# A change to a kernel

A Trainium2 kernel in raw Bass. Each change is traced through the code before it is run; then its result is given, and at the end why.

## The reference

~~~python
import numpy as np
import jax
import jax.numpy as jnp
def _softmax(x, axis=-1):
    return jax.nn.softmax(x, axis=axis)
def _gelu(x):
    return jax.nn.gelu(x, approximate=True)
def _silu(x):
    return jax.nn.silu(x)
def _sigmoid(x):
    return jax.nn.sigmoid(x)
def _layernorm(x, axis=-1, eps=1e-5):
    m = jnp.mean(x, axis=axis, keepdims=True)
    v = jnp.var(x, axis=axis, keepdims=True)
    return (x - m) / jnp.sqrt(v + eps)
def _scatter_add(tgt, idx, src, axis=0):
    return tgt.at[idx].add(src)
def _segment_sum(src, seg, n):
    return jax.ops.segment_sum(src, seg, n)
kernel_name = 'mk_conv_seq_d2_conv_nchw512_610ad9'
def setup_inputs(seed: int = 0):
    np.random.seed(seed)
    _w = jnp.asarray
    def _rec_inputs():
        import jax
        import jax.numpy as jnp
        _gk = jax.random.key(seed)
        x = -0.0002928 + 1 * jax.random.normal(jax.random.fold_in(_gk, 1), (8, 512, 32, 32), jnp.float32)
        return x
    x = _rec_inputs()
    def _L0_conv_setup():
        import jax, jax.numpy as jnp
        import numpy as np
        import math
        B, C, H, W = (8, 512, 32, 32)
        NUM_HEADS = 8
        GROUP = 32
        EPS = 1e-05
        def group_norm(x, w, b):
            Bx, Cx, Hx, Wx = x.shape
            xg = x.reshape(Bx, GROUP, Cx // GROUP, Hx, Wx)
            mean = xg.mean(axis=(2, 3, 4), keepdims=True)
            var = xg.var(axis=(2, 3, 4), keepdims=True)
            xg = (xg - mean) * jax.lax.rsqrt(var + EPS)
            x = xg.reshape(Bx, Cx, Hx, Wx)
            return x * w[None, :, None, None] + b[None, :, None, None]
        key = jax.random.key(seed)
        k1, k2, k3 = jax.random.split(key, 3)
        x = jax.random.normal(k1, (B, C, H, W), dtype=jnp.float32)
        norm_w = jnp.ones((C,), dtype=jnp.float32)
        norm_b = jnp.zeros((C,), dtype=jnp.float32)
        qkv_w = jax.random.normal(k2, (3 * C, C), dtype=jnp.float32) * (1.0 / math.sqrt(C))
        proj_w = jax.random.normal(k3, (C, C), dtype=jnp.float32) * (1.0 / math.sqrt(C))
        proj_b = jnp.zeros((C,), dtype=jnp.float32)
        return {'x': x, 'norm_w': norm_w, 'norm_b': norm_b, 'qkv_w': qkv_w, 'proj_w': proj_w, 'proj_b': proj_b}
    _L0_conv_all = _L0_conv_setup()
    _L0_conv_in = {k: v for k, v in _L0_conv_all.items() if k in ('norm_w', 'norm_b', 'qkv_w', 'proj_w', 'proj_b', )}
    del _L0_conv_all
    def _L1_conv_setup():
        import jax, jax.numpy as jnp
        import numpy as np
        B, C, H, W = (4, 512, 64, 64)
        RED = 8
        D = C // RED
        key = jax.random.key(seed)
        k0, k1, k2, k3, k4, k5 = jax.random.split(key, 6)
        x = jax.random.normal(k0, (B, C, H, W), dtype=jnp.float32)
        Wq = jax.random.normal(k1, (D, C), dtype=jnp.float32) * 0.02
        bq = jax.random.normal(k2, (D,), dtype=jnp.float32) * 0.02
        Wv = jax.random.normal(k3, (C, C), dtype=jnp.float32) * 0.02
        bv = jax.random.normal(k4, (C,), dtype=jnp.float32) * 0.02
        gamma = jax.random.normal(k5, (1,), dtype=jnp.float32) * 0.1
        return {'x': x, 'Wq': Wq, 'bq': bq, 'Wv': Wv, 'bv': bv, 'gamma': gamma}
    _L1_conv_all = _L1_conv_setup()
    _L1_conv_in = {k: v for k, v in _L1_conv_all.items() if k in ('Wq', 'bq', 'Wv', 'bv', 'gamma', )}
    del _L1_conv_all
    return {
        "x": x,
        "L0_conv_norm_w": _L0_conv_in["norm_w"],
        "L0_conv_norm_b": _L0_conv_in["norm_b"],
        "L0_conv_qkv_w": _L0_conv_in["qkv_w"],
        "L0_conv_proj_w": _L0_conv_in["proj_w"],
        "L0_conv_proj_b": _L0_conv_in["proj_b"],
        "L1_conv_Wq": _L1_conv_in["Wq"],
        "L1_conv_bq": _L1_conv_in["bq"],
        "L1_conv_Wv": _L1_conv_in["Wv"],
        "L1_conv_bv": _L1_conv_in["bv"],
        "L1_conv_gamma": _L1_conv_in["gamma"],
    }
def reference(x, L0_conv_norm_w, L0_conv_norm_b, L0_conv_qkv_w, L0_conv_proj_w, L0_conv_proj_b, L1_conv_Wq, L1_conv_bq, L1_conv_Wv, L1_conv_bv, L1_conv_gamma):
    import jax
    import jax.numpy as jnp
    def _L0_conv_ref(x, norm_w, norm_b, qkv_w, proj_w, proj_b):
        import jax, jax.numpy as jnp
        import numpy as np
        import math
        B, C, H, W = (8, 512, 32, 32)
        NUM_HEADS = 8
        GROUP = 32
        EPS = 1e-05
        def group_norm(x, w, b):
            Bx, Cx, Hx, Wx = x.shape
            xg = x.reshape(Bx, GROUP, Cx // GROUP, Hx, Wx)
            mean = xg.mean(axis=(2, 3, 4), keepdims=True)
            var = xg.var(axis=(2, 3, 4), keepdims=True)
            xg = (xg - mean) * jax.lax.rsqrt(var + EPS)
            x = xg.reshape(Bx, Cx, Hx, Wx)
            return x * w[None, :, None, None] + b[None, :, None, None]
        Bx, Cx, Hx, Wx = x.shape
        N = Hx * Wx
        head_dim = Cx // NUM_HEADS
        xn = group_norm(x, norm_w, norm_b)
        qkv = jnp.einsum('bchw,oc->bohw', xn, qkv_w)
        qkv = qkv.reshape(Bx * NUM_HEADS, 3 * head_dim, N)
        q, k, v = jnp.split(qkv, 3, axis=1)
        scale = 1.0 / math.sqrt(math.sqrt(head_dim))
        attn = jnp.einsum('bct,bcs->bts', q * scale, k * scale)
        attn = jax.nn.softmax(attn, axis=-1)
        h = jnp.einsum('bts,bcs->bct', attn, v)
        h = h.reshape(Bx, Cx, Hx, Wx)
        h = jnp.einsum('bchw,oc->bohw', h, proj_w) + proj_b[None, :, None, None]
        return h + x
    def _L1_conv_ref(x, Wq, bq, Wv, bv, gamma):
        import jax, jax.numpy as jnp
        import numpy as np
        B, C, H, W = (4, 512, 64, 64)
        RED = 8
        D = C // RED
        b, c, h, w = x.shape
        n = h * w
        xf = x.reshape(b, c, n)
        q = jnp.einsum('dc,bcn->bnd', Wq, xf) + bq
        k = jnp.einsum('dc,bcn->bdn', Wq, xf) + bq[:, None]
        energy = jnp.einsum('bnd,bdm->bnm', q, k)
        attention = jax.nn.softmax(energy, axis=-1)
        v = jnp.einsum('ec,bcn->ben', Wv, xf) + bv[:, None]
        out = jnp.einsum('bcj,bij->bci', v, attention)
        out = gamma[0] * out.reshape(b, c, h, w) + x
        return out
    def _gn(v, G=32, eps=1e-5):
        B_, C_, H_, W_ = v.shape
        g = v.reshape(B_, G, C_ // G, H_, W_)
        m = jnp.mean(g, axis=(2, 3, 4), keepdims=True)
        s = jnp.var(g, axis=(2, 3, 4), keepdims=True)
        return ((g - m) / jnp.sqrt(s + eps)).reshape(v.shape)
    def _ln_c(v, eps=1e-6):
        m = jnp.mean(v, axis=1, keepdims=True)
        s = jnp.var(v, axis=1, keepdims=True)
        return (v - m) / jnp.sqrt(s + eps)
    def _ln_t(v, eps=1e-5):
        m = jnp.mean(v, axis=-1, keepdims=True)
        s = jnp.var(v, axis=-1, keepdims=True)
        return (v - m) / jnp.sqrt(s + eps)
    def _to_tokens(v):
        B_, C_, H_, W_ = v.shape
        return v.reshape(B_, C_, H_ * W_).transpose(0, 2, 1)
    def _from_tokens(t, like):
        B_, C_, H_, W_ = like.shape
        return t.transpose(0, 2, 1).reshape(B_, C_, H_, W_)
    x = _L0_conv_ref(x, L0_conv_norm_w, L0_conv_norm_b, L0_conv_qkv_w, L0_conv_proj_w, L0_conv_proj_b)
    x = _L1_conv_ref(x, L1_conv_Wq, L1_conv_bq, L1_conv_Wv, L1_conv_bv, L1_conv_gamma)
    return x
_drawn_inputs = setup_inputs
def setup_inputs(seed=0):
    import zlib
    import numpy as np
    out = dict(_drawn_inputs(seed))
    spreads = {'L0_conv_norm_w': (1.0, 0.2), 'L0_conv_norm_b': (0.0, 0.1), 'L0_conv_proj_b': (0.0, 0.1)}
    factors = {'L1_conv_Wq': 8.0, 'L1_conv_bq': 8.0, 'L1_conv_bv': 45.906}
    for name, (base, spread) in spreads.items():
        noise = np.random.default_rng([zlib.crc32(name.encode()), seed]).standard_normal(out[name].shape)
        drawn = base * np.exp(spread * noise) if base else spread * noise
        out[name] = jnp.asarray(drawn.astype(out[name].dtype))
    for name, factor in factors.items():
        out[name] = (out[name] * factor).astype(out[name].dtype)
    return out
~~~

## The kernel

This version passes the check below. Parts that the changes do not touch are left out, as marked.

~~~python
from contextlib import ExitStack
import numpy as np
import concourse.bass as bass
from concourse import mybir
B, C, N = 8, 512, 1024
P = 128
KT = C // P
ST = N // P
QT = ST // 2
HEADS = 8
D = C // HEADS
HALF = 512
NH = N // HALF
GROUPS = 32
EPS = 1e-5
SCALE = float(D) ** -0.5
F32 = mybir.dt.float32
F32R = mybir.dt.float32r
ALU = mybir.AluOpType
ACT = mybir.ActivationFunctionType
AX_X = mybir.AxisListType.X
S = ("s0", "s1")
MISC = ("m0", "m1")
LAST = HEADS - 1
TILES = HEADS * ST + NH * ST
MAX_AHEAD = 11
PROLOGUE = (
# ... lines 28 to 31 left out
FIRST_PROLOGUE = PROLOGUE[2:4] + PROLOGUE[0:2] + PROLOGUE[4:]
# ... lines 33 to 38 left out
STATS_AT = {0: (0, 1, 2), 1: (3, 4, 5), 2: (6, 7)}
MEAN_AT, VAR_AT = 3, 4
NORM_Y = {6: (0, 1), 7: (2, 3)}
NORM_HI = {6: (0,), 7: (1, 2), 8: (3,)}
NORM_LO = {7: (0,), 10: (1,), 11: (2,), 12: (3,)}
RESIDUAL_AT = {1: (0, 1), 2: (2, 3)}
INVERT1_AT = ST + 1
OUTPUT_AT = {ST + 2: 0, ST + 3: 1, ST + 4: 2, ST + 5: 3}
OUT_ORDER = (2, 3, 0, 1)
FIRST_PIECES = 4
PIECES = tuple(slice(i * P, (i + 1) * P) for i in range(FIRST_PIECES)) + (slice(HALF, 3 * N // 4), slice(3 * N // 4, N))
PROJECT_AT = {
# ... lines 51 to 53 left out
LAST_PROJECT = PROJECT_AT[6, 4]
TAIL = (
# ... lines 56 to 58 left out
WHOLE = ((0, 1), (1, 1))
def units(h, j):
    first = second = None
    if h + 2 < HEADS:
        first = {0: ("qk", h + 2, 0, 3), 4: ("qk", h + 2, 1, 3)}.get(j)
        second = {1: ("qk", h + 2, 1, 0), 2: ("qk", h + 2, 1, 1), 3: ("qk", h + 2, 1, 2)}.get(j)
    if h + 3 < HEADS and j >= 5:
        second = ("qk", h + 3, 0, j - 5)
    if (h, j) in PROJECT_AT:
        what = PROJECT_AT[h, j]
        first, second = (*what, 0), (*what, 1)
    return first, second
def max_of(h, j):
    i = h * ST + j + MAX_AHEAD
    return divmod(i, ST) if i < HEADS * ST else None
def max_uses(h, t):
    if h == HEADS:
        return (("acc", ("max", h, t)),) if t % 2 else tuple((MISC[n], ("max", h, t, n)) for n in range(NH))
    if (h == 0 and t in (5, 7)) or (h, t) == (1, 1):
        return tuple((MISC[n], ("max", h, t, n)) for n in range(NH))
    if h == 0 or (h, t) in ((1, 0), (1, 2)):
        return (("acc", ("max", h, t)),)
    return tuple(("m1", ("max", h, t, n)) for n in range(NH))
OUT_PAIRS = ("m0", "m1", "s0", "s1")
def place(what):
    kind = what[0]
    if kind in ("v", "v1"):
        return S[what[1] % 2]
    if kind == "s":
        return S[what[2] % 2]
    if kind == "qk":
        return MISC[what[2]] if what[1] < 2 else "m0"
    if kind == "g":
        return MISC[what[1]]
    return {"pv": "acc", "proj": "m0", "den": "s1"}.get(kind) or OUT_PAIRS[what[1]]
def psum_uses():
    uses = {n: [] for n in (*S, "acc", *MISC)}
    def add(what):
        if what[0] == "max":
            for pair, w in max_uses(what[1], what[2]):
                uses[pair].append(w)
        else:
            uses[place(what)].append(what)
    for what in PROLOGUE:
        if what[0] not in ("vb", "row"):
# ... lines 104 to 119 left out
    for what in LAYER1:
        if what[0] not in ("v1b", "s1"):
# ... lines 122 to 127 left out
USES = psum_uses()
START_LINKS = 5
DVE_LINKS = 12
def pair_of(what):
    return next(pair for pair in USES if what in USES[pair])
def filling(im, what, pair=None):
    pair = pair or pair_of(what)
    signalled = [w for w in USES[pair] if w[0] != "pv" and (w[0], pair) != ("o", "acc")]
    return im * len(signalled) + signalled.index(what) + 1
def use(im, what, pair=None, done=0):
    pair = pair or pair_of(what)
    return 1 + im * len(USES[pair]) + USES[pair].index(what) + done
def slot_of(h):
    return 0 if h == HEADS else h % 3
def set_of(p):
    return p
def attention_kernel(nc, x, wqk, wv, wv1, wp, wq1, pb, norm_w, norm_b, bv1, bq1, gamma, group, ident, out):
    with ExitStack() as ctx:
        def sb(name, shape, dt=F32):
            return ctx.enter_context(nc.sbuf_tensor(name, shape, dt))
        def sem(name):
            return ctx.enter_context(nc.semaphore(name))
        qk_hl = nc.dram_tensor("qk_hl", [HEADS + 1, P, 2, KT * P], F32, kind="Internal").ap()
        v_hl = nc.dram_tensor("v_hl", [P, 2, KT * C], F32, kind="Internal").ap()
        v1_hl = nc.dram_tensor("v1_hl", [P, 2, KT * C], F32, kind="Internal").ap()
        p_hl = nc.dram_tensor("p_hl", [KT, P, 2, C], F32, kind="Internal").ap()
        rden_row = nc.dram_tensor("rden_row", [2, N], F32, kind="Internal").ap()
        v_size = ST * (HEADS // 2) * 3 * D
        v_shape = [P, v_size + D]
        with ExitStack() as shared:
            hh_f, hl_f = (shared.enter_context(nc.sbuf_tensor(n, [P, N], F32)) for n in ("hh_f", "hl_f"))
            wv_f = shared.enter_context(nc.sbuf_tensor("wv_f", [P, 2, KT, C], F32))
            vl_f = shared.enter_context(nc.sbuf_tensor("vl_f", v_shape, F32))
            x_in = shared.enter_context(nc.sbuf_tensor("x_in", [P, KT, N], F32))
# ... lines 162 to 168 left out
        xh = sb("xh", [P, KT, N], F32R)
        xl = sb("xl", [P, KT, N], F32R)
        w_p_0 = sb("w_p", [P, 2, C], F32R)
        w_p_2 = sb("w_p2", [P, 2, C], F32R)
        w_qk = [sb(f"w_qk{i}", [P, 2, KT, P], F32R) for i in range(2)]
        k_hl = [sb(f"k_hl{i}", [P, N], F32R)[:] for i in range(2)]
        q_hh = [sb(f"q_hh{i}", [P, N], F32R)[:] for i in range(2)]
        q_lm = [sb(f"q_lm{i}", [P, N], F32R)[:] for i in range(2)]
        k_h1 = [sb(f"k_h1{i}", [P, N], F32R) for i in range(2)]
        eh = [sb(f"eh{i}", [P, N], F32R) for i in range(2)]
        el = [sb(f"el{i}", [P, N], F32R) for i in range(2)]
        hf = sb("hf", [P, N])
# ... lines 181 to 189 left out
        bq_c, gamma_c = scal[:, 0:1], scal[:, 1:2]
# ... lines 191 to 194 left out
        bank = {n: ctx.enter_context(nc.psum_tensor(f"ps_{n}", [P, N], F32)) for n in ("s0", "s1", "acc", "misc")}
# ... lines 196 to 199 left out
        wqk_out, wv_out, w2_out = sem("wqk_out"), sem("wv_out"), sem("w2_out")
# ... lines 201 to 205 left out
        tail_scaled, tail_hi, tail_lo, tail_end_lo = (
            sem(n) for n in ("tail_scaled", "tail_hi", "tail_lo", "tail_end_lo")
        )
        v_hi, mid_hi, mid_lo = sem("v_hi"), sem("mid_hi"), sem("mid_lo")
        wqk_loaded = [sem(f"wqk_loaded{i}") for i in range(2)]
        wv_loaded, wp_loaded, wp_kept, wp1_read = sem("wv_loaded"), sem("wp_loaded"), sem("wp_kept"), sem("wp1_read")
        k_hi, q_hi, q_dup = sem("k_hi"), sem("q_hi"), sem("q_dup")
        qk_twin = [sem(f"qk_twin{i}") for i in range(2)]
        e_hi, e_full, hi_done, pv_done = sem("e_hi"), sem("e_full"), sem("hi_done"), sem("pv_done")
        h_hi, h_lo, h_scaled = sem("h_hi"), sem("h_lo"), sem("h_scaled")
        den_spread, rden_ready, rden_out, rden_back = (
            sem(n) for n in ("den_spread", "rden_ready", "rden_out", "rden_back")
        )
        t1_filled, t1_drained = sem("t1_filled"), sem("t1_drained")
        residual, o_scaled = sem("residual"), sem("o_scaled")
        out_ready, out_done, dve_step = sem("out_ready"), sem("out_done"), sem("dve_step")
        def half(n):
            return slice(n * HALF, (n + 1) * HALF)
        def rows_of(h):
            return slice(D * (h % 2), D * (h % 2) + D)
        def misc(pair):
            return bank["misc"][:, half(MISC.index(pair))]
        def out_bank(m, n):
            pair = OUT_PAIRS[m]
            return misc(pair) if pair in MISC else bank[pair][:, half(n)]
        def head_v(tile, h, j):
            start = (j * (HEADS // 2) + h // 2) * 3 * D + (h % 2) * D
            return tile[:, start : start + P]
        def heads_v(tile, j):
            return tile[:, 0:v_size].rearrange("p (j a c d) -> p j a c d", j=ST, a=HEADS // 2, c=3)[:, j, :, 0:3:2, :]
        def v1_start(j, m):
            return (j * KT + m) * 3 * D + 2 * D
        def v1_part(tile, j, m):
            return tile[:, v1_start(j, m) : v1_start(j, m) + P]
        def all_v1(tile, j):
            base = tile[:]
            return bass.AP(
                tensor=base.tensor, offset=base.offset + v1_start(j, 0), ap=[list(base.ap[0]), [3 * D, KT], [1, P]]
            )
        def chunk(i):
            return w_v[:, i // 2, 2 * (i % 2) : 2 * (i % 2) + 2, :].rearrange("p k n -> p (k n)")
# ... lines 247 to 260 left out
        def _(sp):
# ... lines 262 to 268 left out
            ):
                sp.dma_start(dst, src).then_inc(consts_in, 16)
            sp.dma_start(wv_f[:, 1].rearrange("p k n -> p (k n)"), wv).then_inc(wv_in, 16)
            sp.dma_start(x_mid[:, 0:2, :].rearrange("p k n -> p (k n)"), wv1).then_inc(w2_in, 16)
# ... lines 273 to 275 left out
            for h in range(2):
                for part in range(2):
                    sp.dma_start(
                        w_qk[h][:, part].rearrange("p k n -> p (k n)").bitcast(F32),
                        wqk_parts[part][:, h * KT * P : (h + 1) * KT * P].bitcast(F32),
                    ).then_inc(wqk_loaded[h], 16)
            sp.wait_ge(w_split, KT)
            for part in range(2):
                sp.dma_start(
                    qk_hl[0:HEADS, :, part, :].rearrange("h p n -> p h n"),
                    wqk_parts[part].rearrange("p (h n) -> p h n", h=HEADS).bitcast(F32),
                ).then_inc(wqk_out, 16)
            for i in range(KT):
                sp.wait_ge(w2_split, i + 1)
                for part, tile in enumerate((w2_high[i].bitcast(F32), w2_raw[i])):
                    if i < KT // 2:
                        dst = v1_hl[:, part, i * N : (i + 1) * N]
                    else:
                        t = NH * (i - KT // 2)
                        dst = p_hl[t : t + NH, :, part, :].rearrange("t p n -> p t n")
                        tile = tile.rearrange("p (t n) -> p t n", t=NH)
                    sp.dma_start(dst, tile).then_inc(w2_out, 16)
            sp.wait_ge(w2_split, KT + 1)
            for part, tile in enumerate((wq1_high.bitcast(F32), wq1_raw)):
                sp.dma_start(qk_hl[HEADS, :, part, :], tile).then_inc(w2_out, 16)
            sp.wait_ge(w_split, KT + 1)
            sp.dma_start(v_hl.rearrange("p a (k n) -> p a k n", k=KT), w_v[:].bitcast(F32)).then_inc(wv_out, 16)
            def load_wqk(h):
                i = h % 2
                sp.dma_start(w_qk[i][:].bitcast(F32), qk_hl[h].rearrange("p a (k n) -> p a k n", k=KT)).then_inc(
                    wqk_loaded[i], 16
                )
            def load_wp(p):
                sp.dma_start(w_p[p].bitcast(F32), p_hl[p]).then_inc(wp_loaded, 16)
            def load_wv(src):
                for part in range(2):
                    sp.dma_start(
                        w_v[:, part].rearrange("p k n -> p (k n)").bitcast(F32), src[:, part]
                    ).then_inc(wv_loaded, 16)
            def load_wv1(part):
                high, low = v1_hl[:, 0], v1_hl[:, 1].rearrange("p (k n) -> p k n", k=KT)
                if part == 0:
                    sp.dma_start(w_v[:, 0].rearrange("p k n -> p (k n)").bitcast(F32), high).then_inc(wv_loaded, 16)
                k = slice(part * KT // 2, (part + 1) * KT // 2)
                sp.dma_start(w_v[:, 1, k, :].bitcast(F32), low[:, k, :]).then_inc(wv_loaded, 16)
            def wait_filled(im, what):
                sp.wait_ge(filled[pair_of(what)], filling(im, what))
            def wait_drained(im, what):
                sp.wait_ge(drained[pair_of(what)], use(im, what, done=1))
            def twin(im, h):
                if h > 1:
                    wait_filled(im, ("s", h - 2, ST - 1))
                else:
                    wait_drained(im, ("qk", h, 1))
                sp.dma_start(k_h1[h % 2][0:D, :].bitcast(F32), k_hl[slot_of(h)][0:D, :].bitcast(F32)).then_inc(
                    qk_twin[h % 2], 16
                )
            def max_row(im, h, n):
                sp.wait_ge(max_ready, NH * (im * (HEADS + 1) + h) + n + 1)
                sp.dma_start(
                    q_lm[slot_of(h)][D : D + 1, half(n)].bitcast(F32), mx[h % 2][:, n * QT : (n + 1) * QT].bitcast(F32)
                ).then_inc(row_back, 16)
            def prologue(im):
                wait_filled(im, ("qk", 0, 1))
                load_wqk(2)
                twin(im, 0)
                wait_filled(im, ("qk", 1, 1))
                load_wqk(3)
                twin(im, 1)
                for n in range(NH):
                    max_row(im, 0, n)
            def spread_denominators(b, h):
                sp.wait_ge(drained["acc"], use(b, ("pv", h), done=1))
                r = rows_of(h + 1).start
                sp.dma_start(den_c[:], hf[r : r + 1, :]).then_inc(den_spread, 16)
            def return_inverses(b, h):
                sp.wait_ge(rden_ready, b * LAST + h + 1)
                sp.dma_start(rden_row[h % 2].rearrange("(p c) -> p c", p=P), rden_c[:]).then_inc(rden_out, 16)
                sp.wait_ge(rden_out, 16 * (b * LAST + h + 1))
                sp.dma_start(
                    hl[set_of(h // 2)][rows_of(h), :].bitcast(F32), rden_row[h % 2 : h % 2 + 1, :].to_broadcast([D, N])
                ).then_inc(rden_back, 16)
# ... lines 358 to 400 left out
            prologue(0)
            sp.wait_ge(w2_out, (2 * KT + 2) * 16)
            for p in (0, 2):
                sp.dma_start(w_p[p].bitcast(F32), p_hl[p]).then_inc(wp_kept, 16)
# ... lines 405 to 411 left out
        def _(pool):
# ... lines 413 to 415 left out
            nc.gpsimd.memset(k_h1[0][:].bitcast(F32), -1.0)
            nc.gpsimd.memset(k_h1[1][:].bitcast(F32), -1.0).then_inc(ones_set, 1)
            pool.wait_ge(ones_set, 1)
            def invert_deviation(im):
                pool.wait_ge(var_ready, im + 1)
                nc.gpsimd.tensor_tensor(rstd_c, var_c, minus_half, ALU.pow).then_inc(rstd_ready, 1)
            invert_deviation(0)
            for i, (raw, high) in enumerate((*zip(w2_raw, w2_high), (wq1_raw, wq1_high))):
                pool.wait_ge(w2_hi, i + 1)
                nc.gpsimd.tensor_tensor(raw, raw, high.bitcast(F32), ALU.subtract).then_inc(w2_split, 1)
            pool.wait_ge(wqk_out, 2 * 16)
            for j in range(ST):
# ... lines 428 to 461 left out
        def _(act):
            act.sem_inc(t1_drained, 1)
            act.wait_ge(wqk_in, 16)
            for i in range(KT):
                c = slice(i * N, (i + 1) * N)
                nc.scalar.activation(wqk_high[:, c], wqk_raw[:, c], ACT.Copy).then_inc(w_hi, 1)
            act.wait_ge(consts_in, 16 * 8)
            def norm_hi_part(im, k):
                act.wait_ge(y_ready, im * KT + k + 1)
                nc.scalar.activation(xh[:, k, :], x_in[:, k, :], ACT.Identity, bias=nb_c[:, k : k + 1]).then_inc(norm_hi, 1)
            def wait_filled(im, what, pair=None):
                act.wait_ge(filled[pair or pair_of(what)], filling(im, what, pair))
            def split_v(im, j, layer):
                wait_filled(im, (("v", "v1")[layer], j))
                ps = bank[S[j % 2]][:, 0:C]
                if layer:
                    dst, ps = all_v1(vh, j), ps.rearrange("p (m n) -> p m n", m=KT)
                else:
                    dst, ps = heads_v(vh, j), ps.rearrange("p (a c d) -> p a c d", c=2, d=D)
                nc.scalar.activation(dst, ps, ACT.Copy).then_inc(v_hi, 1)
            def split_qk(im, h, n):
                wait_filled(im, ("qk", h, n))
                s, c, ps = slot_of(h), half(n), misc(pair_of(("qk", h, n)))
                nc.scalar.activation(k_hl[s][0:D, c], ps[D:P, :], ACT.Copy).then_inc(k_hi, 1)
                nc.scalar.activation(q_hh[s][0:D, c], ps[0:D, :], ACT.Copy).then_inc(q_hi, 1)
            def twin_q(im, h, n):
                s, c = slot_of(h), half(n)
                act.wait_ge(q_hi, im * HEADS * NH + h * NH + n + 1)
                nc.scalar.activation(q_hh[s][D:P, c], q_hh[s][0:D, c].bitcast(F32), ACT.Copy).then_inc(q_dup, 1)
            def exp_high(b, i, src, width, scale):
                act.wait_ge(hi_done, 1 + b * TILES + max(i - 1, 0))
                nc.scalar.activation(eh[i % 2][:, 0:width], src, ACT.Exp, scale=scale).then_inc(e_hi, 1)
            def exp_full(src, scale):
                nc.scalar.activation(src, src, ACT.Exp, scale=scale).then_inc(e_full, 1)
            def head_exp_high(im, i):
                wait_filled(im, ("s", *divmod(i, ST)))
                exp_high(im, i, bank[S[i % 2]][:], N, SCALE)
            def head_exp_full(i):
                exp_full(bank[S[i % 2]][:], SCALE)
            def prologue(im, steps):
                for what in steps:
                    if what[0] in ("v", "vb"):
                        split_v(im, what[1], 0)
                    if what[0] == "qk":
                        split_qk(im, *what[1:])
                        twin_q(im, *what[1:])
                if steps is FIRST_PROLOGUE:
                    act.wait_ge(w2_out, (2 * KT + 2) * 16)
                    act.wait_ge(wv_out, 16)
                head_exp_high(im, 0)
                head_exp_full(0)
            for k in range(KT):
                norm_hi_part(0, k)
            act.wait_ge(wv_in, 16)
            nc.scalar.activation(w_v[:, 0], wv_f[:, 1], ACT.Copy).then_inc(w_hi, 1)
            act.wait_ge(w2_in, 3 * 16)
            for raw, high in (*zip(w2_raw, w2_high), (wq1_raw, wq1_high)):
                nc.scalar.activation(high, raw, ACT.Copy).then_inc(w2_hi, 1)
            act.wait_ge(wqk_out, 2 * 16)
            prologue(0, FIRST_PROLOGUE)
            def image(b, last):
                def copy_head(h):
                    act.wait_ge(pv_done, 1 + b * TILES + (h + 1) * ST)
                    act.wait_ge(h_lo, 1 + b * LAST + h)
                    nc.scalar.activation(hf[:], bank["acc"][:], ACT.Copy).then_inc(drained["acc"], 1)
                def head_hi(h):
                    act.wait_ge(h_scaled, b * LAST + h + 1)
                    r = rows_of(h)
                    nc.scalar.activation(hh[set_of(h // 2)][r, :], hf[r, :], ACT.Copy).then_inc(h_hi, 1)
                def tail_hi_piece(i):
                    if i < len(PIECES) - 1:
                        act.wait_ge(tail_scaled, b * (len(PIECES) - 1) + i + 1)
                    else:
                        act.wait_ge(drained["acc"], use(b, ("pv", LAST), done=1))
                    r, c = rows_of(LAST), PIECES[i]
                    nc.scalar.activation(hh[3][r, c], hf[r, c], ACT.Copy).then_inc(tail_hi, 1)
                for h in range(HEADS):
                    for j in range(ST):
# ... lines 540 to 555 left out
                def mid_hi_part(m, n):
                    what = ("out", m, n)
                    act.wait_ge(drained[pair_of(what)], use(b, what, done=1))
                    nc.scalar.activation(xh[:, m, half(n)], x_mid[:, m, half(n)], ACT.Copy).then_inc(mid_hi, 1)
                tail_hi_piece(3)
                tail_hi_piece(4)
                mid_hi_part(0, 0)
                mid_hi_part(1, 0)
                tail_hi_piece(5)
                for m in range(2, KT):
                    mid_hi_part(m, 0)
                for m in range(KT):
                    mid_hi_part(m, 1)
                def split_g(n):
                    wait_filled(b, ("g", n))
                    for dst, r in ((q_hh[0], slice(0, P)), (k_h1[0], slice(0, D)), (k_hl[0], slice(0, D))):
                        last_part = nc.scalar.activation(
                            dst[r, half(n)], misc(MISC[n])[r, :], ACT.Identity, bias=bq_c[r, :]
                        )
                    last_part.then_inc(g_hi, 1)
                def exp1_high(i):
                    act.wait_ge(t1_filled, b * NH * ST + i + 1)
                    exp_high(b, HEADS * ST + i, bank["s0"][:, half(i % 2)], HALF, 1.0)
                for what in LAYER1:
                    if what[0] == "g":
                        split_g(what[1])
                    if what[0] in ("v1", "v1b"):
                        split_v(b, what[1], 1)
                    if what[0] == "s1":
                        exp1_high(0)
                def copy_outputs():
                    act.wait_ge(pv_done, 1 + b * TILES + (HEADS + 1) * ST)
                    nc.scalar.activation(hh_f[:], bank["acc"][:], ACT.Copy).then_inc(drained["acc"], 1)
                    wait_filled(b, ("den", 0))
                    nc.scalar.activation(hf[:, half(0)], bank["s1"][:, half(0)], ACT.Copy).then_inc(drained["s1"], 1)
                for i in range(NH * ST):
                    if i:
                        exp1_high(i)
                    exp_full(bank["s0"][:, half(i % 2)], 1.0)
                    for k in RESIDUAL_AT.get(i, ()):
                        act.wait_ge(mid_lo, (b + 1) * NH * KT)
                        nc.scalar.activation(
                            x_mid[:, k, :], x_mid[:, k, :], ACT.Identity, bias=gb_c[:, k : k + 1]
# ... lines 599 to 604 left out
                wait_filled(b, ("den", 1))
                nc.scalar.activation(hf[:, half(0)], bank["s1"][:, half(0)], ACT.Copy).then_inc(drained["s1"], 1)
            for b in range(B):
                image(b, b == B - 1)
# ... lines 609 to 611 left out
        def _(dve):
# ... lines 613 to 622 left out
            def first_link(ins):
                ins.then_inc(dve_step, 1)
                first_links[0] += 1
                dve.wait_ge(dve_step, first_links[0])
            first_link(nc.vector.tensor_scalar(gb_c, bv_c, gamma_c, None, ALU.mult))
            def statistics(i):
                k, n = divmod(i, NH)
                return nc.vector.bn_stats(stats[:, k, n, :], x_in[:, k, half(n)])
            def channel_moments(link, last_stats):
                link(last_stats)
                nc.vector.memset(dev_c, 0.0)
                for k in range(KT):
                    last = nc.vector.bn_aggr(mv[:, k, :], stats[:, k, :, :])
                last.then_inc(stat_ready, 1)
            def group_mean(im, link):
                dve.wait_ge(stat_ready, im * 2 + 1)
                dve.wait_ge(grp_filled, im * 2 + 1)
                nc.vector.tensor_copy(mean_c, bank["s1"][:, HALF : HALF + KT]).then_inc(mean_taken, 1)
                dve.wait_ge(mean_taken, im + 1)
                link(nc.vector.tensor_tensor(dev_c, mv[:, :, 0], mean_c, ALU.subtract))
                link(nc.vector.tensor_tensor(dev_c, dev_c, dev_c, ALU.mult))
                nc.vector.tensor_tensor(dev_c, dev_c, mv[:, :, 1], ALU.add).then_inc(stat_ready, 1)
            def group_variance(im, link):
                dve.wait_ge(grp_filled, im * 2 + 2)
                nc.vector.tensor_scalar(var_c, bank["s1"][:, HALF : HALF + KT], EPS, None, ALU.add).then_inc(var_ready, 1)
                dve.wait_ge(rstd_ready, im + 1)
                link(nc.vector.tensor_tensor(fac_c, rstd_c, nw_c, ALU.mult))
            def norm_y(k):
                c = slice(k, k + 1)
                nc.vector.tensor_scalar(
                    x_in[:, k, :], x_in[:, k, :], mean_c[:, c], fac_c[:, c], ALU.subtract, ALU.mult
                ).then_inc(y_ready, 1)
            def norm_lo_part(im, k):
                dve.wait_ge(norm_hi, im * KT + k + 1)
                nc.vector.scalar_tensor_tensor(
                    out=xl[:, k, :], in0=x_in[:, k, :], scalar=nb_c[:, k : k + 1],
                    in1=xh[:, k, :].bitcast(F32), op0=ALU.add, op1=ALU.subtract,
                ).then_inc(norm_lo, 1)
            def wait_filled(im, what, pair=None):
                dve.wait_ge(filled[pair or pair_of(what)], filling(im, what, pair))
            def drain(ins, what, pair=None):
                ins.then_inc(drained[pair or pair_of(what)], 1)
            def split_v_lo(im, j, layer):
                dve.wait_ge(v_hi, im * 2 * ST + layer * ST + j + 1)
                ps = bank[S[j % 2]][:, 0:C]
                if layer:
                    low, high, ps = all_v1(vl, j), all_v1(vh, j), ps.rearrange("p (m n) -> p m n", m=KT)
                else:
                    low, high = heads_v(vl, j), heads_v(vh, j)
                    ps = ps.rearrange("p (a c d) -> p a c d", c=2, d=D)
                drain(nc.vector.tensor_tensor(low, ps, high.bitcast(F32), ALU.subtract), (("v", "v1")[layer], j))
            def lo_k(im, h, n):
                s, c, ps = slot_of(h), half(n), misc(pair_of(("qk", h, n)))
                dve.wait_ge(k_hi, im * HEADS * NH + h * NH + n + 1)
                nc.vector.tensor_tensor(k_hl[s][D:P, c], ps[D:P, :], k_hl[s][0:D, c].bitcast(F32), ALU.subtract)
            def lo_q(im, h, n):
                s, c, ps = slot_of(h), half(n), misc(pair_of(("qk", h, n)))
                dve.wait_ge(q_hi, im * HEADS * NH + h * NH + n + 1)
                drain(
                    nc.vector.tensor_tensor(q_lm[s][0:D, c], ps[0:D, :], q_hh[s][0:D, c].bitcast(F32), ALU.subtract),
                    ("qk", h, n),
                )
            def row_max(im, h, t, only=None):
                for n, (pair, what) in enumerate(max_uses(h, t)):
                    if only not in (None, n):
                        continue
                    wait_filled(im, what)
                    if pair == "acc":
                        ps = bank["acc"][:].rearrange("p (a n) -> p a n", a=NH)
                        drain(nc.vector.reduce_max(mx_half[h % 2][:, t, :], ps, AX_X), what)
                    else:
                        drain(nc.vector.reduce_max(mx_half[h % 2][:, t, n : n + 1], misc(pair), AX_X), what)
            def full_max(im, h, n):
                for t in (n * QT + QT - 2, n * QT + QT - 1):
                    pair, what = max_uses(h, t)[-1]
                    dve.wait_ge(drained[pair], use(im, what, done=1))
                tiles = slice(n * QT, (n + 1) * QT)
                nc.vector.reduce_max(mx[h % 2][:, tiles], mx_half[h % 2][:, tiles, :], AX_X).then_inc(max_ready, 1)
            def prologue(im, steps):
                for what in steps:
                    if what[0] in ("v", "vb"):
                        split_v_lo(im, what[1], 0)
                    if what[0] == "qk":
                        lo_k(im, *what[1:])
                        lo_q(im, *what[1:])
                    if what[0] == "max":
                        row_max(im, *what[1:])
                        if what[1] == 0 and what[2] % QT == QT - 1:
                            full_max(im, 0, what[2] // QT)
# ... lines 712 to 721 left out
            dve.wait_ge(w_hi, KT + 1)
            nc.vector.tensor_tensor(w_v[:, 1], wv_f[:, 1], w_v[:, 0].bitcast(F32), ALU.subtract).then_inc(w_split, 1)
            assert first_links[0] == START_LINKS, first_links
            prologue(0, FIRST_PROLOGUE)
            def image(b, last):
                steps = [0]
                def link(ins):
                    ins.then_inc(dve_step, 1)
                    steps[0] += 1
                    dve.wait_ge(dve_step, b * DVE_LINKS + START_LINKS + steps[0])
                def exp_lo(i, emptied, src, width):
                    dve.wait_ge(e_full, b * TILES + i + 1)
                    dve.wait_ge(pv_done, 1 + b * TILES + max(i - 1, 0))
                    nc.vector.tensor_tensor(
                        el[i % 2][:, 0:width], src, eh[i % 2][:, 0:width].bitcast(F32), ALU.subtract
                    ).then_inc(emptied, 1)
                def head_exp_lo(h, j):
                    exp_lo(h * ST + j, drained[S[j % 2]], bank[S[j % 2]][:], N)
                def add_proj(m, n):
                    what = ("proj", m, n)
                    wait_filled(b, what)
                    if what == PROJECT_AT[5, 6]:
                        dve.wait_ge(mid_loaded, 16 * (b + 1))
                    x_part = x_mid[:, m, half(n)]
                    drain(
                        nc.vector.scalar_tensor_tensor(
                            out=x_part, in0=misc("m0"), scalar=pb_c[:, m : m + 1], in1=x_part, op0=ALU.add, op1=ALU.add
                        ),
                        what,
                    )
                def invert_denominators(h):
                    dve.wait_ge(den_spread, 16 * (b * LAST + h + 1))
                    nc.vector.reciprocal(rden_c[:], den_c[:]).then_inc(rden_ready, 1)
                def normalise_piece(i):
                    r, den_rows, c = rows_of(LAST), rows_of(LAST + 1), PIECES[i]
                    link(nc.vector.reciprocal(hf[r, c], bank["acc"][den_rows, c]))
                    nc.vector.tensor_tensor(hf[r, c], bank["acc"][r, c], hf[r, c], ALU.mult).then_inc(
                        drained["acc"] if i == len(PIECES) - 1 else tail_scaled, 1
                    )
# ... lines 761 to 786 left out
                def add_out(m, n):
                    what = ("out", m, n)
                    wait_filled(b, what)
                    x_part = x_mid[:, m, half(n)]
                    if (m, n) in WHOLE:
                        added = nc.vector.scalar_tensor_tensor(
                            out=x_part, in0=out_bank(m, n), scalar=pb_c[:, m : m + 1], in1=x_part, op0=ALU.add, op1=ALU.add
                        )
                    else:
                        added = nc.vector.tensor_tensor(x_part, out_bank(m, n), x_part, ALU.add)
                    drain(added, what)
                def mid_lo_part(m, n):
                    dve.wait_ge(mid_hi, b * NH * KT + n * KT + m + 1)
                    nc.vector.tensor_tensor(
                        xl[:, m, half(n)], x_mid[:, m, half(n)], xh[:, m, half(n)].bitcast(F32), ALU.subtract
                    ).then_inc(mid_lo, 1)
                dve.wait_ge(pv_done, 1 + b * TILES + HEADS * ST)
                normalise_piece(4)
                add_out(0, 0)
                add_out(1, 0)
                normalise_piece(5)
                dve.wait_ge(tail_hi, (b + 1) * len(PIECES))
                r, c = rows_of(LAST), PIECES[-1]
                nc.vector.tensor_tensor(hl[3][r, c], hf[r, c], hh[3][r, c].bitcast(F32), ALU.subtract).then_inc(tail_end_lo, 1)
                for n in range(NH):
                    for m in range(0 if n else 2, KT):
                        add_out(m, n)
                    for m in range(KT):
                        mid_lo_part(m, n)
                def lo_g(n):
                    dve.wait_ge(g_hi, b * NH + n + 1)
                    for dst, r in ((q_lm[0], slice(0, D)), (k_hl[0], slice(D, P))):
                        low = nc.vector.scalar_tensor_tensor(
                            out=dst[r, half(n)], in0=misc(MISC[n])[r, :], scalar=bq_c[r, :],
                            in1=q_hh[0][r, half(n)].bitcast(F32), op0=ALU.add, op1=ALU.subtract,
                        )
                    drain(low, ("g", n))
                for what in LAYER1:
                    if what[0] == "g":
                        lo_g(what[1])
                    if what[0] in ("v1", "v1b"):
                        split_v_lo(b, what[1], 1)
                    if what[0] == "max":
                        row_max(b, *what[1:])
                        if what[2] % QT == QT - 1:
                            full_max(b, HEADS, what[2] // QT)
                def out_of(m):
                    return bank[("acc", "misc")[m // 2]][:, half(m % 2)]
                def scale_output(n, m):
                    src = out_of(m) if n else outs[m]
                    return nc.vector.scalar_tensor_tensor(
                        out=outs[m], in0=src, scalar=gamma_c, in1=hf[:, half(1)], op0=ALU.mult, op1=ALU.mult
                    )
# ... lines 840 to 871 left out
                for m in OUT_ORDER:
                    if m >= 2:
                        wait_filled(b, ("o", 1), MISC[m - 2])
                        drain(scale_output(1, m), ("o", 1), MISC[m - 2])
                    if m == 0:
# ... lines 877 to 886 left out
        def _(pe):
# ... lines 888 to 891 left out
            def group_average(im, which, values):
                pe.wait_ge(stat_ready, im * 2 + which + 1)
                nc.tensor.matmul(bank["s1"][:, HALF : HALF + KT], grp[:], values, start=True, stop=True).then_inc(
                    grp_filled, 1
                )
            def wait_free(im, what, pair=None):
                pe.wait_ge(drained[pair or pair_of(what)], use(im, what, pair))
            def wait_drained(im, what):
                pe.wait_ge(drained[pair_of(what)], use(im, what, done=1))
            def fill(ins, what, pair=None):
                ins.then_inc(filled[pair or pair_of(what)], 1)
            def product(ps, weights, moving, start, stop):
                (w_high, w_low), (m_high, m_low) = weights, moving
                nc.tensor.matmul(ps, w_high, m_high, start=start, stop=False)
                nc.tensor.matmul(ps, w_high, m_low, start=False, stop=False)
                return nc.tensor.matmul(ps, w_low, m_high, start=False, stop=stop)
# ... lines 908 to 921 left out
            def qk_part(im, h, n, k):
                what = ("qk", h, n)
                w = w_qk[h % 2]
                if k == 0:
                    wait_free(im, what)
                    if n == 0:
                        pe.wait_ge(wqk_loaded[h % 2], 16 * (im * (HEADS // 2 + (h + 1) % 2) + h // 2 + 2))
                last = product(
                    misc(place(what)), (w[:, 0, k, :], w[:, 1, k, :]), (xh[:, k, half(n)], xl[:, k, half(n)]),
# ... lines 931 to 955 left out
            def scores(h, ps, keys, n):
                s = slot_of(h)
                nc.tensor.matmul(ps, k_hl[s][:, keys], q_hh[s][:, half(n)], start=True, stop=False)
                return nc.tensor.matmul(
                    ps, k_h1[h % 2][0 : D + 1, keys], q_lm[s][0 : D + 1, half(n)], start=False, stop=True
                )
            def key_tiles(h, j):
                if h < LAST:
                    return ((j, 0), (j, 1))
                n, pair = divmod(j, ST // NH)
                return ((2 * pair, n), (2 * pair + 1, n))
            def head_scores(im, h, j):
                what = ("s", h, j)
                wait_free(im, what)
                if j == 0:
                    pe.wait_ge(row_back, 16 * NH * (im * (HEADS + 1) + h + 1))
                    pe.wait_ge(qk_twin[h % 2], 16 * (im * (HEADS // 2) + h // 2 + 1))
                for a, (key, n) in enumerate(key_tiles(h, j)):
                    last = scores(h, bank[S[j % 2]][:, half(a)], slice(key * P, (key + 1) * P), n)
                fill(last, what)
# ... lines 976 to 994 left out
            def image(b, last_image):
# ... lines 996 to 1009 left out
                def head_pv_lo(h, j):
                    i = h * ST + j
                    wait_drained(b, ("s", h, j))
                    for a, (key, n) in enumerate(key_tiles(h, j)):
                        last = nc.tensor.matmul(
                            bank["acc"][:, half(n)], head_v(vh, h, key), el[i % 2][:, half(a)],
                            start=False, stop=key == ST - 1,
                        )
                    last.then_inc(pv_done, 1)
                def project_pair(ps, p, m, n, start, stop):
                    w, i, c = slice(m * P, (m + 1) * P), set_of(p), half(n)
                    return product(ps, (w_p[p][:, 0, w], w_p[p][:, 1, w]), (hh[i][:, c], hl[i][:, c]), start, stop)
# ... lines 1022 to 1053 left out
                def unit(work):
                    if work and work[0] == "qk":
                        qk_part(b, *work[1:])
                    if work and work[0] == "proj":
                        project_first(*work[1:])
# ... lines 1059 to 1080 left out
                        unit(second)
                        if h == LAST and j in (4, 5):
                            project_last(j - 4, 0, 2)
                project_last(2, 0, 2)
                head_pv_lo(LAST, ST - 1)
                for m, n, p in TAIL:
                    project_last(m, n, p)
                def project_g(n):
                    what = ("g", n)
                    if n == 0:
                        pe.wait_ge(wqk_loaded[0], 16 * (b * (HEADS // 2 + 1) + HEADS // 2 + 2))
                    wait_free(b, what)
                    w = w_qk[0]
                    for k in range(KT):
                        pe.wait_ge(mid_lo, b * NH * KT + n * KT + k + 1)
                        last = product(
                            misc(place(what)), (w[:, 0, k, :], w[:, 1, k, :]), (xh[:, k, half(n)], xl[:, k, half(n)]),
                            k == 0, k == KT - 1,
                        )
                    fill(last, what)
                def scores1(i):
                    n, j = divmod(i, ST)
                    if i == 0:
                        pe.wait_ge(row_back, 16 * NH * (b + 1) * (HEADS + 1))
                        wait_drained(b, ("v1", ST - 2))
                    pe.wait_ge(t1_drained, 1 + b * NH * ST + max(i - 1, 0))
                    scores(HEADS, bank["s0"][:, half(i % 2)], slice(j * P, (j + 1) * P), n).then_inc(t1_filled, 1)
                for what in LAYER1:
                    if what[0] == "g":
                        project_g(what[1])
                    if what[0] == "v1":
                        project_v(b, what[1], 1)
                    if what[0] == "v1a":
                        project_v(b, what[1], 1, range(KT // 2))
# ... lines 1115 to 1121 left out
                def out_of(m):
                    return bank[("acc", "misc")[m // 2]][:, half(m % 2)]
                def out_pair(m):
                    return MISC[m - 2] if m >= 2 else "acc"
                def pv_hi1(n, j):
                    i = HEADS * ST + n * ST + j
                    pe.wait_ge(e_hi, b * TILES + i + 1)
                    moving = eh[i % 2][:, 0:HALF]
                    for m in OUT_ORDER:
                        if j == 0 and m != 1:
                            wait_free(b, ("o", n), out_pair(m))
                        nc.tensor.matmul(out_of(m), v1_part(vh, j, m), moving, start=j == 0, stop=False)
                        nc.tensor.matmul(out_of(m), v1_part(vl, j, m), moving, start=False, stop=False)
                    if j == 0:
                        wait_free(b, ("den", n))
                    nc.tensor.matmul(den, ones[:], moving, start=j == 0, stop=False).then_inc(hi_done, 1)
                def pv_lo1(n, j):
                    i = HEADS * ST + n * ST + j
# ... lines 1140 to 1172 left out
def kernel(x, L0_conv_norm_w, L0_conv_norm_b, L0_conv_qkv_w, L0_conv_proj_w, L0_conv_proj_b, L1_conv_Wq, L1_conv_bq, L1_conv_Wv, L1_conv_bv, L1_conv_gamma):
    import concourse.bacc as bacc
    from concourse.bass_utils import run_bass_kernel_spmd
    def array(a):
        return np.ascontiguousarray(np.asarray(a))
    def by_channel(v):
        return array(v).reshape(KT, P).T
    def stationary(w):
        return array(w).reshape(-1, KT, P).transpose(2, 1, 0)
# ... lines 1182 to 1200 left out
    aps = [nc.dram_tensor(n, a.shape, F32, kind="ExternalInput").ap() for n, a in arrays.items()]
    out = nc.dram_tensor("out", (B, C, N), F32, kind="ExternalOutput").ap()
# ... lines 1203 to 1207 left out
~~~

## The check

Each version is built for the chip and then run in the instruction-level simulator with its race detector on. The run must end, and the outputs must be finite and agree with the reference within bounds. A version can fail by a data race, a semaphore race, a deadlock, NaN or inf, wrong values, a read of memory that it has not written, or a refusal by the build. The simulator fills memory that was never written with NaN and refuses most reads of bytes that still belong to an earlier tile. The race detector takes semaphore waits and drains, with what follows from them, as order. Queue order serves between TensorE's matmuls and transposes, except in the row-tile case below; on another engine it does not order a compute instruction's write after an earlier compute instruction's read, whatever the distance. It also counts as data races, when nothing orders them, two engines on one PSUM bank and 32-partition quadrant, reads included; two matmuls from different row tiles of one tiling mode into one bank and quadrant; and two Pool instructions in which different Q7 cores both read or both write the same 16 partitions, the cores being counted from each operand's start partition. A wait on an engine's compute instruction covers its earlier compute instructions. Most reads of SBUF or PSUM bytes last written under another tensor's name are refused, padding included.

## Change 1, to the kernel above

~~~diff
--- before.py
+++ after.py
@@ -218,6 +218,7 @@
         )
         t1_filled, t1_drained = sem("t1_filled"), sem("t1_drained")
         residual, o_scaled = sem("residual"), sem("o_scaled")
+        g_low, g_sum = sem("g_low"), sem("g_sum")
         out_ready, out_done, dve_step = sem("out_ready"), sem("out_done"), sem("dve_step")
         def half(n):
             return slice(n * HALF, (n + 1) * HALF)
@@ -297,14 +298,18 @@
                     sp.dma_start(dst, tile).then_inc(w2_out, 16)
             sp.wait_ge(w2_split, KT + 1)
             for part, tile in enumerate((wq1_high.bitcast(F32), wq1_raw)):
-                sp.dma_start(qk_hl[HEADS, :, part, :], tile).then_inc(w2_out, 16)
+                rows = slice(part * D, part * D + D)
+                sp.dma_start(
+                    qk_hl[HEADS, :, 0, :].rearrange("p (k n) -> p k n", k=KT)[:, :, rows],
+                    tile.rearrange("p (k n) -> p k n", k=KT)[:, :, rows],
+                ).then_inc(w2_out, 16)
             sp.wait_ge(w_split, KT + 1)
             sp.dma_start(v_hl.rearrange("p a (k n) -> p a k n", k=KT), w_v[:].bitcast(F32)).then_inc(wv_out, 16)
             def load_wqk(h):
-                i = h % 2
-                sp.dma_start(w_qk[i][:].bitcast(F32), qk_hl[h].rearrange("p a (k n) -> p a k n", k=KT)).then_inc(
-                    wqk_loaded[i], 16
-                )
+                i, parts = h % 2, slice(0, 1 if h == HEADS else 2)
+                sp.dma_start(
+                    w_qk[i][:, parts].bitcast(F32), qk_hl[h].rearrange("p a (k n) -> p a k n", k=KT)[:, parts]
+                ).then_inc(wqk_loaded[i], 16)
             def load_wp(p):
                 sp.dma_start(w_p[p].bitcast(F32), p_hl[p]).then_inc(wp_loaded, 16)
             def load_wv(src):
@@ -568,10 +573,10 @@
                     mid_hi_part(m, 1)
                 def split_g(n):
                     wait_filled(b, ("g", n))
-                    for dst, r in ((q_hh[0], slice(0, P)), (k_h1[0], slice(0, D)), (k_hl[0], slice(0, D))):
-                        last_part = nc.scalar.activation(
-                            dst[r, half(n)], misc(MISC[n])[r, :], ACT.Identity, bias=bq_c[r, :]
-                        )
+                    nc.scalar.activation(hf[0:D, half(n)], misc(MISC[n])[D:P, :], ACT.Copy).then_inc(g_low, 1)
+                    act.wait_ge(g_sum, b * NH + n + 1)
+                    for dst in (q_hh[0][0:D, half(n)], q_hh[0][D:P, half(n)], k_hl[0][0:D, half(n)], k_h1[0][0:D, half(n)]):
+                        last_part = nc.scalar.activation(dst, hf[0:D, half(n)], ACT.Copy)
                     last_part.then_inc(g_hi, 1)
                 def exp1_high(i):
                     act.wait_ge(t1_filled, b * NH * ST + i + 1)
@@ -814,13 +819,15 @@
                     for m in range(KT):
                         mid_lo_part(m, n)
                 def lo_g(n):
+                    dve.wait_ge(g_low, b * NH + n + 1)
+                    g = hf[0:D, half(n)]
+                    nc.vector.scalar_tensor_tensor(
+                        out=g, in0=misc(MISC[n])[0:D, :], scalar=bq_c[0:D, :], in1=g, op0=ALU.add, op1=ALU.add
+                    ).then_inc(g_sum, 1)
                     dve.wait_ge(g_hi, b * NH + n + 1)
-                    for dst, r in ((q_lm[0], slice(0, D)), (k_hl[0], slice(D, P))):
-                        low = nc.vector.scalar_tensor_tensor(
-                            out=dst[r, half(n)], in0=misc(MISC[n])[r, :], scalar=bq_c[r, :],
-                            in1=q_hh[0][r, half(n)].bitcast(F32), op0=ALU.add, op1=ALU.subtract,
-                        )
-                    drain(low, ("g", n))
+                    high = q_hh[0][0:D, half(n)].bitcast(F32)
+                    nc.vector.tensor_tensor(q_lm[0][0:D, half(n)], g, high, ALU.subtract)
+                    drain(nc.vector.tensor_tensor(k_hl[0][D:P, half(n)], g, high, ALU.subtract), ("g", n))
                 for what in LAYER1:
                     if what[0] == "g":
                         lo_g(what[1])
@@ -1093,10 +1100,11 @@
                     w = w_qk[0]
                     for k in range(KT):
                         pe.wait_ge(mid_lo, b * NH * KT + n * KT + k + 1)
-                        last = product(
-                            misc(place(what)), (w[:, 0, k, :], w[:, 1, k, :]), (xh[:, k, half(n)], xl[:, k, half(n)]),
-                            k == 0, k == KT - 1,
-                        )
+                        for x_part in (xh, xl):
+                            last = nc.tensor.matmul(
+                                misc(place(what)), w[:, 0, k, :], x_part[:, k, half(n)],
+                                start=k == 0 and x_part is xh, stop=k == KT - 1 and x_part is xl,
+                            )
                     fill(last, what)
                 def scores1(i):
                     n, j = divmod(i, ST)
~~~

### Trace

1. Hunks in order.
- Two semaphores are added: `g_low` and `g_sum`.
- SP setup: both `wq1` stores now go to `qk_hl[HEADS, :, 0, :]`. Columns 0:64 of each k block come from the high tile and 64:128 from the low one.
- `load_wqk`: for h == HEADS only part 0 is loaded.
- ACT `split_g`: one PSUM copy into `hf[0:D, half(n)]`, a wait on `g_sum`, then four copies out of `hf`.
- DVE `lo_g`: one sum into `hf`, then two subtractions.
- PE `project_g`: two matmuls per k, with `w[:, 0]` against `xh` and `xl`.

2. Do the two stores cover all that is loaded? The view is [128, 4, 128]. Part 0 writes n in 0:64 and part 1 writes n in 64:128, for all four k, so part 0 of `qk_hl[8]` is filled and the two DMAs share no byte. Runs are 256 bytes, with few descriptors. Both still wait on `w2_split >= 5`, and each still adds 16. `w2_out` reaches 8 + 2 = 10 increments of 16, which is exactly `(2 * KT + 2) * 16`. Later users of the source tiles keep their waits.

3. Part 1 of `qk_hl[8]` is now never written. Does anything read it? For h = 8, `parts = slice(0, 1)`, so the load moves [128,1,4,128] on both sides. For h = 2..7, `parts` is 0:2 as before. `project_g` reads only `w[:, 0, k, :]`. The call that loads HEADS stands in left-out lines. The printed wait `16 * (b * 5 + 6)` still counts one increment for it: for image 0, two initial DMAs and heads 2, 4, 6 and 8 give 6.

4. Are the two column halves of the wq1 weight the same matrix? The array is built in left-out lines. The old code answers from use. It took the high part of k from PSUM rows 0:D into `k_hl[0][0:D]`, and the low part from rows D:P less `q_hh[0][D:P]`. `scores` adds these as one k against a `q_hh` whose halves must both be q. So rows D:P held the same g, with the same bias. After the change, PSUM rows 0:64 hold Wh·(xh+xl) and rows 64:128 hold Wl·(xh+xl). Their sum plus bias is g, with a small Wl·xl term that the old three products dropped. The value is at least as accurate.

5. Matmul flags. k=0 with `xh` starts, k=0 with `xl` accumulates, k=1 and 2 accumulate, and k=3 with `xl` stops. `last` is that final one and `fill` hangs on it. There is one group per bank, m0 for n=0 and m1 for n=1. Waits on `mid_lo` for each k are intact and cover `xh` through the DVE's own wait on `mid_hi`.

6. Handshake, image 0, n=0:
- ACT waits for g filled, copies m0 rows 64:128 into `hf` rows 0:64, and `g_low` becomes 1.
- DVE waits `g_low >= 1`, reads m0 rows 0:64 and `hf`, writes `hf`, and `g_sum` becomes 1.
- ACT waits `g_sum >= 1`, makes four copies, and the last one raises `g_hi` to 1.
- DVE waits `g_hi >= 1`, then subtracts twice and drains g.

For n=1 the values are 2. For image 7, n=1, they are 7·2+2 = 16, and 16 increments have been made. Each semaphore has one incrementer and one waiter, and the increments are chained, so neither wait can be met by a wrong one.

7. Same-engine hazards. ACT reads `hf` after its own write, through g_low and g_sum. DVE reads g after its own write, through g_sum, ACT and g_hi. The four ACT copies only read `hf`, and their destinations are disjoint. `g_hi` on the last of them covers all four. The two DVE subtractions write `q_lm[0][0:D]` and `k_hl[0][D:P]`, and ACT's rows of `k_hl[0]` are 0:D. The drain on the second covers the first.

8. Could the new wait close a cycle? ACT now stalls at g until DVE reaches the same g in `LAYER1`. Before it, DVE runs `mid_lo_part` up to n=1, which needs `mid_hi` increments that ACT issues before `LAYER1`. Between g entries, DVE needs `v_hi` from ACT entries earlier in the same list, and fills from PE, which walks that list too. Nothing printed before a DVE g entry needs an ACT action after the same entry. No cycle appears.

9. Is `hf[0:64]` free at `split_g`? Its last users are those of head 6: the ACT copy into `hf`, the GpSimd scaling, `head_hi(6)`, and the low subtraction behind `h_lo`. The denominator row that SP reads for head 6 is `rows_of(7).start` = 64, outside the range. For head 5 it is row 0, but `copy_head(6)` rewrote that row afterwards. Head 7 works in rows 64:128 throughout: `normalise_piece`, `tail_hi_piece` and the `hl[3]` subtraction. Head 6's GpSimd work ends at `h_lo`, which PE awaits before it fills the outputs of the DVE `add_out` drains, which ACT awaits in `mid_hi_part`, and a wait covers earlier instructions. The first new write is ordered.

10. And afterwards? ACT's next printed write is `hf[:, half(0)]` in `copy_outputs`, behind `pv_done`. DVE reads of `hf` in `lo_g` end at the drain of g, which PE must pass before the max matmuls and `row_back`. PE's layer-1 pv work comes after that, so the chain holds for ACT's own reads too, since DVE awaited `g_hi`. The writer of `hf[:, half(1)]` for the inverses is in left-out lines on DVE. It must follow denominators that PE finished after that same chain.

11. PSUM neighbours. ACT's read of m0 is complete before DVE reads it, through `g_low`. ACT on m1 beside DVE on m0 uses two different banks, 512 fp32 each. PE refills m0 only after the drain, which now comes after every PSUM read of that g.

12. Operand legality. The ACT copies shift partitions 64 to 0 and 0 to 64, as `split_qk` and `twin_q` do. `scalar_tensor_tensor` takes a single PSUM tensor, plus `hf` and `bq_c`, both starting at partition 0. The DVE subtractions read `hf` and `q_hh[0]`, both from partition 0. The Trainium skill's page "VectorE: DVE Perf Modes" ties the hang to SBUF inputs that start in different quadrants, and these start in the same one; only the output starts at 64. In the changed lines all F32R matmul operands receive F32R writes, or bitcast DMAs as earlier.

13. Are high and low consistent? Both q copies and both k copies are conversions of the same fp32 g. Subtracting `q_hh[0][0:D]` therefore gives the right remainder for k too. `k_h1[0]` row D keeps its -1 because only rows 0:D are written, and `q_lm[0]` row D is still SP's.

14. Weighing. No fault was found. The riskiest new access is ACT's write to `hf[0:D, half(n)]`, a buffer shared with the heads and the output stage. `act.wait_ge(drained[pair_of(what)], use(b, what, done=1))` in `mid_hi_part` closes it from before, and `pv_done` in `copy_outputs` from after. The remaining doubt lies in left-out lines: a further reader of `qk_hl[HEADS]` part 1, or another use of `hf`. The forecast is that the version should pass.

Verdict before the run: it passes the check (chance of passing: 87 in 100).

### Result

The version passed the check. It also gave the right result on a Trainium2 chip.

## Why change 1 passed

A near version produced NaN or inf:

~~~text
NonfiniteError: qk_hl has 65536 nan elements, 50%
~~~

From that version to this one:

~~~diff
--- before.py
+++ after.py
@@ -307,8 +307,8 @@
             sp.dma_start(v_hl.rearrange("p a (k n) -> p a k n", k=KT), w_v[:].bitcast(F32)).then_inc(wv_out, 16)
             def load_wqk(h):
-                i = h % 2
-                sp.dma_start(w_qk[i][:].bitcast(F32), qk_hl[h].rearrange("p a (k n) -> p a k n", k=KT)).then_inc(
-                    wqk_loaded[i], 16
-                )
+                i, parts = h % 2, slice(0, 1 if h == HEADS else 2)
+                sp.dma_start(
+                    w_qk[i][:, parts].bitcast(F32), qk_hl[h].rearrange("p a (k n) -> p a k n", k=KT)[:, parts]
+                ).then_inc(wqk_loaded[i], 16)
             def load_wp(p):
                 sp.dma_start(w_p[p].bitcast(F32), p_hl[p]).then_inc(wp_loaded, 16)
~~~

The change stores only the packed `wq1` weights: both DMAs write `qk_hl[HEADS, :, 0, :]`, `rows` 0:64 from the high tile and 64:128 from the low one, for all four k blocks. Part 1 of `qk_hl[HEADS]` therefore gets no write in the printed lines. The place most likely to break is the load. `parts = slice(0, 1 if h == HEADS else 2)` keeps it to part 0, and `project_g` reads only `w[:, 0, k, :]`.

The near version loads the whole `qk_hl[h]`. One slot is 128 × 2 × 512 = 131072 elements and its part 1 is 65536, so the message "65536 nan elements, 50%" matches the unwritten half of one slot. Only the load differs between the two versions, so the reader is almost certainly the HEADS load, whose call is in left-out lines. The deciding rule comes from the check and the message: DRAM scratch never written holds NaN, and an fp32 load of it fails, even if no matmul would use the values.

The arithmetic holds because the rows 0:64 and 64:128 of the bank are added with the bias into `hf` before g is split. The `g_low`, `g_sum` and `g_hi` waits order that exchange.

The trace in hindsight. Step 3 decided it: it asked who reads the unwritten part 1 and closed that with `parts` and `w[:, 0, k, :]`. Recounted: `w2_out` gets 8 + 2 = 10 increments, `wqk_loaded[0]` needs 6 for image 0, and `g_sum` ends at 16. Step 4 inferred the duplicated `wq1` columns from use, since the array is built in left-out lines. Steps 8 to 10 rested partly on left-out lines for the list order, head 6's scaling and the later `hf` writers. The pass settles, for the simulator, the doubts about another reader of part 1 and about other uses of `hf`. The correct result on the chip is a separate observation and does not prove every ordering there.

To carry over. When a change stops writing part of a DRAM scratch tensor, check that every load of that slot shrinks with it, including loads whose extra bytes no computation would use.
